# A change to a kernel

A Trainium2 kernel in Tile for eight cores. Each change is traced through the code before it is run; then its result is given, and at the end why.

## The inputs

From the reference program:

~~~python
kernel_name = 'mk_adaln_d1_jaxref_r8_8ffec9'
~~~

The reference program's inputs, by name, type and shape, before any split over the cores:

~~~text
L0_attn_hidden_states: bfloat16 [2, 512, 256]
L0_attn_Wq: bfloat16 [2048, 256]
L0_attn_Wk: bfloat16 [512, 256]
L0_attn_Wv: bfloat16 [512, 256]
L0_attn_Wo: bfloat16 [256, 2048]
L0_ffn_gate_w: bfloat16 [8, 256]
L0_ffn_w1: bfloat16 [704, 256]
L0_ffn_w3: bfloat16 [704, 256]
L0_ffn_w2: bfloat16 [256, 704]
L0_ffn_a1: bfloat16 [8, 16, 256]
L0_ffn_b1: bfloat16 [8, 704, 16]
L0_ffn_a3: bfloat16 [8, 16, 256]
L0_ffn_b3: bfloat16 [8, 704, 16]
L0_ffn_a2: bfloat16 [8, 16, 704]
L0_ffn_b2: bfloat16 [8, 256, 16]
L0_c: bfloat16 [2, 256]
L0_wmod: bfloat16 [256, 1536]
~~~

## The kernel

This version passes the check below. Lines that stand in the diff are not repeated here, as marked.

~~~python
import numpy as np
import concourse.bass as bass
import concourse.tile as tile
from concourse import mybir
from concourse.libnrt import (
    PhysicalAddress,
    get_dma_mask_from_physical,
    logical_to_physical_core_id,
)
BF = mybir.dt.bfloat16
F32 = mybir.dt.float32
U32 = mybir.dt.uint32
FR = mybir.dt.float32r
ACT = mybir.ActivationFunctionType
OP = mybir.AluOpType
GROUP = [list(range(8))]
REGIONS = ((0, 32, 2.0 ** -17), (32, 512, 2.0 ** -52))
def input_shard_spec():
    all8 = ("core_a", "core_b", "hbm")
    four = ("core_b", "hbm")
    return {
        "L0_attn_hidden_states": ("core_a", None, None),
        "L0_attn_Wq": (four, None),
        "L0_attn_Wk": (four, None),
        "L0_attn_Wv": (four, None),
        "L0_attn_Wo": (None, four),
        "L0_c": ("core_a", None),
        "L0_ffn_w1": (all8, None),
        "L0_ffn_w3": (all8, None),
        "L0_ffn_w2": (all8, None),
        "L0_ffn_a1": (all8, None, None),
        "L0_ffn_a3": (all8, None, None),
        "L0_ffn_a2": (all8, None, None),
        "L0_ffn_b1": (None, all8, None),
        "L0_ffn_b3": (None, all8, None),
        "L0_ffn_b2": (None, all8, None),
    }
# ... lines 38 to 44 stand in the diff
    mine = [e for e in range(16) if free >> e & 1][:n]
    assert len(mine) == n
    return sum(1 << e for e in mine)
def _reduce_scatter_sends(tc, cc, recv_sem, dst, src):
    for arm in tc.SwitchCoreId([mybir.EngineType.Pool], n=128):
        r = arm.logical % 8
        chip = arm.logical - r
        taken, out = 0, []
        for j in range(4):
            peer = chip + (r // 4) * 4 + j
            ph = logical_to_physical_core_id(peer, arm.node_id_4)
            pa = PhysicalAddress.from_phys(ph)
            m = _engines(arm.pa.phys, ph, taken, 4)
            taken |= m
            out.append(
                bass.RemoteDMATransfer(
                    dma_engine_mask=m,
                    srcs=[bass.Src(src[:, j, :])],
                    dsts=[bass.Dst(dst[:, r % 4, :], rid=pa.rid, pnc=pa.pnc, write_sem=recv_sem.sem)],
                )
            )
        cc.remote_dma_fused(out)
def kernel(tc, ins, outs):
    nc = tc.nc
    out = outs[0]
    X = ins["L0_attn_hidden_states"]
    pid = nc.sync.partition_id()
    rope_dram = nc.inline_tensor(_rope_table(), name="rope_tab")
    with tc.sbuf_pool(name="const", bufs=1) as cp:
        ident = cp.tile([128, 128], BF, name="ident")
        identf = cp.tile([128, 128], F32, name="identf")
        expid = cp.tile([128, 128], F32, name="expid")
        xs = cp.tile([128, 4, 256], BF, name="xs")
        xown = cp.tile([128, 256], BF, name="xown")
        wq = cp.tile([128, 4, 256], BF, name="wq")
        wkv = cp.tile([128, 2, 256], BF, name="wkv")
        wo = cp.tile([128, 2, 512], BF, name="wo")
        cT = cp.tile([128, 2], BF, name="cT")
        wmod = cp.tile([128, 2, 1536], BF, name="wmod")
        rope = cp.tile([128, 2, 512], F32, name="rope")
        gw = cp.tile([8, 256], BF, name="gw")
        w2a2 = cp.tile([48, 704], BF, name="w2a2")
        w1a1 = cp.tile([104, 256], BF, name="w1a1")
        w3a3 = cp.tile([104, 256], BF, name="w3a3")
        b1b2 = cp.tile([120, 8, 16], BF, name="b1b2")
        b3 = cp.tile([88, 8, 16], BF, name="b3")
        mine = cp.tile([128, 912], BF, name="mine")
        w13T = cp.tile([128, 4, 768], BF, name="w13T")
        a13T = cp.tile([128, 4, 128], BF, name="a13T")
        w2T = cp.tile([128, 6, 256], BF, name="w2T")
        a2T = cp.tile([128, 6, 128], BF, name="a2T")
        bT = cp.tile([128, 2, 768], BF, name="bT")
        b2T = cp.tile([128, 256], BF, name="b2T")
        recv = cp.tile([128, 4, 256], F32, name="recv")
# ... lines 99 to 118 stand in the diff
        nc.scalar.dma_start(out=wmod[:, :, 0:512], in_=wm[:, :, 0:512])
        nc.sync.dma_start(out=wkv[:, 0, :], in_=ins["L0_attn_Wk"][:, :])
        nc.sync.dma_start(out=wkv[:, 1, :], in_=ins["L0_attn_Wv"][:, :])
        nc.sync.dma_start(out=wq[:], in_=ins["L0_attn_Wq"][:, :].rearrange("(b p) d -> p b d", p=128))
        nc.scalar.dma_start(out=rope[:], in_=rope_dram[:, :, :])
        nc.sync.dma_start(out=w1a1[0:88, :], in_=ins["L0_ffn_w1"][:, :])
        nc.gpsimd.dma_start(out=w1a1[88:104, :], in_=ins["L0_ffn_a1"][0, :, :])
        nc.sync.dma_start(out=w3a3[0:88, :], in_=ins["L0_ffn_w3"][:, :])
        nc.gpsimd.dma_start(out=w3a3[88:104, :], in_=ins["L0_ffn_a3"][0, :, :])
        nc.sync.dma_start(out=w2a2[0:32, :], in_=ins["L0_ffn_w2"][:, :])
        nc.gpsimd.dma_start(out=w2a2[32:48, :], in_=ins["L0_ffn_a2"][0, :, :])
        nc.sync.dma_start(out=b1b2[0:88], in_=ins["L0_ffn_b1"][:, :, :].rearrange("e f r -> f e r"))
        nc.gpsimd.dma_start(out=b1b2[88:120], in_=ins["L0_ffn_b2"][:, :, :].rearrange("e o r -> o e r"))
        nc.sync.dma_start(out=b3[:], in_=ins["L0_ffn_b3"][:, :, :].rearrange("e f r -> f e r"))
        nc.sync.dma_start(out=wmod[:, :, 512:1536], in_=wm[:, :, 512:1536])
# ... lines 134 to 155 stand in the diff
            nc.scalar.activation(ce[:], cT[:], ACT.Exp, scale=-1.0)
            nc.vector.tensor_scalar(ce[:], ce[:], 1.0, None, op0=OP.add)
            nc.vector.reciprocal(ce[:], ce[:])
            nc.vector.tensor_tensor(scf[:], ce[:], cT[:], op=OP.mult)
            nc.vector.tensor_copy(sc[:, 0, :], scf[:])
            nc.vector.tensor_tensor(sc[:, 1, :], scf[:], sc[:, 0, :], op=OP.subtract)
            def mod_cols(pm, vs):
# ... lines 163 to 232 stand in the diff
            for g in range(2):
# ... lines 234 to 341 stand in the diff
                cc.wait_inc(sr, 16, acquire=[recv[:]])
# ... lines 343 to 351 stand in the diff
            z2 = wk.tile([128, 256], F32, name="z2")
            hT2 = wk.tile([128, 2, 128], BF, name="hT2")
            hT2l = wk.tile([128, 2, 128], BF, name="hT2l")
# ... lines 355 to 374 stand in the diff
            ixf = wk.tile([128, 2], F32, name="ixf")
            w0 = wk.tile([128, 2], F32, name="w0")
            nc.vector.tensor_copy(lg[:], pl[:])
# ... lines 378 to 388 stand in the diff
            mkT = wk.tile([128, 2, 128], BF, name="mkT")
            pt = ps.tile([128, 2, 128], BF, name="pt2", tag="m", bufs=2)
            for s in range(2):
                nc.tensor.transpose(pt[:, s, :], mk[:, s, :], ident[:])
# ... lines 393 to 431 stand in the diff
                cc.wait_inc(sf, inc, acquire=[every[:]])
            nc.sync.dma_start(out=out[:, :, :].rearrange("b (t p) d -> p (b t) d", p=128), in_=every[:])
~~~

## The check

Each version is built for the chip and then run in the instruction-level simulator with its race detector on. The run must end, and the outputs must be finite and agree with the reference within bounds. A version can fail by a data race, a semaphore race, a deadlock, NaN or inf, wrong values, a read of memory that it has not written, or a refusal by the build. The simulator fills memory that was never written with NaN and refuses most reads of bytes that still belong to an earlier tile. Tile gives a tile its slot at its first write; tiles of one tag take their slots in the order in which the code first writes them, while other ready work may be reordered; a deadlock over slots is found when the kernel is built.

## Change 1, to the kernel above

~~~diff
--- before.py
+++ after.py
@@ -38,7 +38,8 @@
 def _rope_table():
     inv = 1.0 / 10000.0 ** (np.arange(0, 64, 2, dtype=np.float32) / 64)
     fr = (np.arange(512, dtype=np.float32)[:, None] * inv[None, :]).T
-    both = np.stack([np.tile(np.cos(fr), (4, 1)), np.tile(np.sin(fr), (4, 1))], 1)
+    cos, sin = np.cos(fr), np.sin(fr)
+    both = np.stack([np.concatenate([cos, cos] * 2), np.concatenate([-sin, sin] * 2)], 1)
     return np.ascontiguousarray(both.astype(np.float32))
 def _engines(src, dst, taken, n):
     free = get_dma_mask_from_physical(src, dst) & ~taken
@@ -99,20 +100,29 @@
         every = cp.tile([128, 8, 256], BF, name="every")
         part = cp.tile([128, 4, 256], F32, name="part")
         yfin = cp.tile([128, 256], BF, name="yfin")
-        gab = cp.tile([128, 256], F32, name="gab")
-        gbb = cp.tile([128, 256], F32, name="gbb")
+        gg = cp.tile([128, 2, 256], F32, name="gg")
         x1 = cp.tile([128, 256], F32, name="x1")
         modT = cp.tile([128, 12], F32, name="modT")
         hT = cp.tile([128, 2, 2, 512], BF, name="hT")
-        wqT = cp.tile([128, 2, 2, 2, 2, 2, 32], BF, name="wqT")
-        wkT = cp.tile([128, 2, 2, 2, 2, 32], BF, name="wkT")
+        wqT = cp.tile([128, 2, 4, 2, 2, 64], BF, name="wqT")
+        wkT = cp.tile([128, 2, 2, 2, 64], BF, name="wkT")
         wvT = cp.tile([128, 2, 128], BF, name="wvT")
         woT = cp.tile([128, 4, 256], BF, name="woT")
         gT = cp.tile([128, 2, 8], BF, name="gT")
         vx = cp.tile([128, 4, 2, 192], FR, name="vx")
         vlo = cp.tile([128, 4, 2, 64], BF, name="vlo")
         aT = cp.tile([128, 4, 2, 512], BF, name="aT")
-        k1 = cp.tile([128, 2, 512], F32, name="k1")
+        kT = cp.tile([128, 512], F32, name="kT")
+        nc.scalar.preload_act_table_set("natural_log_exp_and_others")
+        nc.gpsimd.memset(identf[:], 1.0)
+        nc.gpsimd.affine_select(out=identf[:], in_=identf[:], compare_op=OP.is_equal, fill=0.0, base=0, pattern=[[-1, 128]], channel_multiplier=1)
+        nc.gpsimd.tensor_copy(ident[:], identf[:])
+        ones = cp.tile([128, 8, 64], F32, name="ones")
+        eps = cp.tile([128, 1], F32, name="eps")
+        nc.vector.memset(eps[:], 1e-5)
+        nc.vector.memset(ones[:], 1.0)
+        for o in (0, 128):
+            nc.vector.tensor_copy(vx[:, :, :, o:o + 64].rearrange("p t g d -> p (t g) d"), ones[:])
         nc.sync.dma_start(out=xs[:], in_=X[0, :, :].rearrange("(t p) d -> p t d", p=128))
         nc.scalar.dma_start(out=cT[:], in_=ins["L0_c"][0, :].rearrange("(k p) -> p k", p=128), allow_slow_non_contiguous=True)
         wm = ins["L0_wmod"][:, :].rearrange("(k p) n -> p k n", p=128)
@@ -134,22 +144,13 @@
         nc.sync.dma_start(out=wo[:], in_=ins["L0_attn_Wo"][:, :].rearrange("(b p) c -> p b c", p=128))
         nc.gpsimd.dma_start(out=gw[:], in_=ins["L0_ffn_gate_w"][:, :])
         nc.sync.dma_start(out=xown[:], in_=X[0, bass.ds((pid % 4) * 128, 128), :])
-        nc.gpsimd.memset(identf[:], 1.0)
-        nc.gpsimd.affine_select(out=identf[:], in_=identf[:], compare_op=OP.is_equal, fill=0.0, base=0, pattern=[[-1, 128]], channel_multiplier=1)
-        nc.gpsimd.tensor_copy(ident[:], identf[:])
-        ones = cp.tile([128, 64], F32, name="ones")
-        nc.gpsimd.memset(ones[:], 1.0)
-        for t in range(4):
-            for g in range(2):
-                for o in (0, 128):
-                    nc.gpsimd.tensor_copy(vx[:, t, g, o:o + 64], ones[:])
         nc.gpsimd.iota(expid[:], pattern=[[1, 8], [0, 16]], base=0, channel_multiplier=0, allow_small_or_imprecise_dtypes=True)
         nc.gpsimd.memset(w13T[:, :, 704:768], 0.0)
         nc.gpsimd.memset(bT[:, :, 704:768], 0.0)
         nc.gpsimd.memset(mine[:, 240:288], 0.0)
         with tc.psum_pool(name="ps", bufs=1) as ps, tc.sbuf_pool(name="wk", bufs=2) as wk:
-            def small(shape, dt=F32):
-                return ps.tile(shape, dt, name="qp", tag="qp", bufs=2)
+            def bank(shape, dt=F32):
+                return ps.tile(shape, dt, name="b", tag="b", bufs=4)
             ce = wk.tile([128, 2], F32, name="ce")
             sc = wk.tile([128, 2, 2], BF, name="sc")
             scf = wk.tile([128, 2], F32, name="scf")
@@ -163,70 +164,73 @@
                 for v in vs:
                     for kk in range(4):
                         nc.tensor.matmul(pm[:, v:v + 1], lhsT=wmod[:, kk % 2, v * 128:(v + 1) * 128], rhs=sc[:, kk // 2, kk % 2:kk % 2 + 1], start=(kk == 0), stop=(kk == 3))
-            def mod_bcast(pg, c0):
+            def mod_bcast(dst, c0):
                 for kk in range(4):
-                    nc.tensor.matmul(pg[:, 0:256], lhsT=sc[:, kk // 2, kk % 2:kk % 2 + 1].broadcast_to([128, 128]), rhs=wmod[:, kk % 2, c0:c0 + 256], start=(kk == 0), stop=(kk == 3))
-            pm = small([128, 512])
-            mod_cols(pm, range(4))
-            nc.vector.tensor_copy(modT[:, 0:2], pm[:, 0:2])
-            nc.vector.tensor_scalar(modT[:, 2:4], pm[:, 2:4], 1.0, None, op0=OP.add)
+                    nc.tensor.matmul(dst, lhsT=sc[:, kk // 2, kk % 2:kk % 2 + 1].broadcast_to([128, 128]), rhs=wmod[:, kk % 2, c0:c0 + 256], start=(kk == 0), stop=(kk == 3))
             st = wk.tile([128, 4, 6], F32, name="st")
             mv = wk.tile([128, 4, 2], F32, name="mv")
             rs = wk.tile([128, 4], F32, name="rs")
+            nm = wk.tile([128, 4], F32, name="nm")
             z = wk.tile([128, 4, 256], F32, name="z", bufs=1)
             for t in range(4):
                 nc.vector.bn_stats(st[:, t, :], xs[:, t, :])
                 nc.vector.bn_aggr(mv[:, t, :], st[:, t, :])
-            nc.vector.tensor_scalar(rs[:], mv[:, :, 1], 1e-5, None, op0=OP.add)
-            nc.scalar.activation(rs[:], rs[:], ACT.Ln)
+            nc.scalar.activation(rs[:], mv[:, :, 1], ACT.Ln, bias=eps[:])
             nc.scalar.activation(rs[:], rs[:], ACT.Exp, scale=-0.5)
+            nc.vector.scalar_tensor_tensor(nm[:], mv[:, :, 0], -1.0, rs[:], op0=OP.mult, op1=OP.mult)
             for t in range(4):
-                eng = nc.vector if t % 2 == 0 else nc.gpsimd
-                eng.tensor_scalar(z[:, t, :], xs[:, t, :], mv[:, t, 0:1], rs[:, t:t + 1], op0=OP.subtract, op1=OP.mult)
-            pt = small([128, 2, 2, 128], BF)
+                if t % 2 == 0:
+                    nc.vector.tensor_scalar(z[:, t, :], xs[:, t, :], mv[:, t, 0:1], rs[:, t:t + 1], op0=OP.subtract, op1=OP.mult)
+                else:
+                    nc.scalar.activation(z[:, t, :], xs[:, t, :], ACT.Identity, bias=nm[:, t:t + 1], scale=rs[:, t:t + 1])
+            pm = bank([128, 512])
+            mod_cols(pm, range(4))
+            nc.vector.tensor_copy(modT[:, 0:2], pm[:, 0:2])
+            nc.vector.tensor_scalar(modT[:, 2:4], pm[:, 2:4], 1.0, None, op0=OP.add)
+            pt = bank([128, 2, 2, 128], BF)
             for k in range(2):
                 for w in range(2):
                     nc.tensor.transpose(pt[:, w, k], wkv[:, w, k * 128:(k + 1) * 128], ident[:])
-            for k in range(2):
-                for rep in range(2):
-                    nc.scalar.copy(wkT[:, k, :, :, rep, :], pt[:, 0, k, :].rearrange("p (g f d) -> p f g d", g=2, f=2))
+            pkw = pt[:, 0].rearrange("p k (g d) -> p k g d", g=2)
+            nc.scalar.copy(wkT[:, :, 0], pkw)
+            nc.scalar.copy(wkT[:, :, 1, :, 0:32], pkw[:, :, :, 32:64])
+            nc.scalar.copy(wkT[:, :, 1, :, 32:64], pkw[:, :, :, 0:32])
             nc.scalar.copy(wvT[:], pt[:, 1])
             for k in range(2):
-                pt = small([128, 4, 128], BF)
+                pt = bank([128, 4, 128], BF)
                 for b in range(4):
                     nc.tensor.transpose(pt[:, b, :], wq[:, b, k * 128:(k + 1) * 128], ident[:])
-                for g in range(2):
-                    for f in range(2):
-                        nc.scalar.copy(wqT[:, k, f, :, g, :, :], pt[:, 2 * g:2 * g + 2, :].rearrange("p q (e f d) -> p f q e d", e=2, f=2)[:, f])
+                pq = pt[:].rearrange("p b (e d) -> p (b e) d", e=2).rearrange("p (g a) d -> p a g d", g=2)
+                nc.scalar.copy(wqT[:, k, :, 0], pq)
+                nc.scalar.copy(wqT[:, k, :, 1, :, 0:32], pq[:, :, :, 32:64])
+                nc.scalar.copy(wqT[:, k, :, 1, :, 32:64], pq[:, :, :, 0:32])
             for k in range(2):
-                pt = small([128, 512])
+                pt = bank([128, 512])
                 for t in range(4):
                     nc.tensor.transpose(pt[:, t * 128:(t + 1) * 128], z[:, t, k * 128:(k + 1) * 128], identf[:])
                 hf = wk.tile([128, 512], F32, name="hf")
+                nc.scalar.activation(hT[:, 0, k, :], pt[:], ACT.Identity, scale=modT[:, 2 + k:3 + k], bias=modT[:, k:k + 1])
                 nc.vector.tensor_scalar(hf[:], pt[:], modT[:, 2 + k:3 + k], modT[:, k:k + 1], op0=OP.mult, op1=OP.add)
-                nc.scalar.copy(hT[:, 0, k, :], hf[:])
                 nc.vector.tensor_tensor(hT[:, 1, k, :], hf[:], hT[:, 0, k, :], op=OP.subtract)
-            def rope_pair(w, dst):
-                halves = []
+            def rope_pair(w, dst, add):
+                uv = []
                 for f in range(2):
-                    p = small([128, 512])
+                    p = bank([128, 512])
                     for k in range(4):
                         nc.tensor.matmul(p[:], lhsT=w(k % 2, f), rhs=hT[:, k // 2, k % 2, :], start=(k == 0), stop=(k == 3))
-                    halves.append(p)
-                m = wk.tile([128, 4, 512], F32, name="m", bufs=2)
-                nc.vector.tensor_tensor(m[:, 0], halves[0][:], rope[:, 0], op=OP.mult)
-                nc.vector.tensor_tensor(m[:, 1], halves[0][:], rope[:, 1], op=OP.mult)
-                nc.vector.tensor_tensor(m[:, 2], halves[1][:], rope[:, 1], op=OP.mult)
-                nc.vector.tensor_tensor(m[:, 3], halves[1][:], rope[:, 0], op=OP.mult)
-                nc.gpsimd.tensor_tensor(dst[:, 0], m[:, 0], m[:, 2], op=OP.subtract)
-                nc.gpsimd.tensor_tensor(dst[:, 1], m[:, 1], m[:, 3], op=OP.add)
-            def emit_q(quad):
-                q = wk.tile([128, 2, 512], F32, name="q", bufs=2)
-                rope_pair(lambda k, f: wqT[:, k, f, quad], q)
-                return q
-            rope_pair(lambda k, f: wkT[:, k, f], k1)
-            qs = [emit_q(0)]
-            pv = small([128, 4, 128])
+                    uv.append(p)
+                m = wk.tile([128, 2, 512], F32, name="m", bufs=2)
+                for f in range(2):
+                    nc.vector.tensor_tensor(m[:, f], uv[f][:], rope[:, f], op=OP.mult)
+                add.tensor_tensor(dst, m[:, 0], m[:, 1], op=OP.add)
+            def emit_q(a, add):
+                q = wk.tile([128, 512], F32, name="q", bufs=2)
+                rope_pair(lambda k, f: wqT[:, k, a, f], q[:], add)
+                qs[a] = q
+            qs = {}
+            rope_pair(lambda k, f: wkT[:, k, f], kT[:], nc.vector)
+            emit_q(0, nc.vector)
+            pv = bank([128, 4, 128])
             for t in range(4):
                 for k in range(4):
                     nc.tensor.matmul(pv[:, t, :], lhsT=hT[:, k // 2, k % 2, t * 128:(t + 1) * 128], rhs=wvT[:, k % 2, :], start=(k == 0), stop=(k == 3))
@@ -234,108 +238,118 @@
                 nc.scalar.copy(vx[:, :, g, 64:128], pv[:, :, 64 * g:64 * g + 64])
                 nc.vector.tensor_tensor(vlo[:, :, g, :], pv[:, :, 64 * g:64 * g + 64], vx[:, :, g, 64:128].bitcast(F32), op=OP.subtract)
             Ps = {}
-            def emit_scores(quad):
-                for j in range(4):
-                    n = 512 - 128 * j
-                    s = ps.tile([128, 4, 512], F32, name="s", tag="s", bufs=1)
-                    for f in range(2):
-                        for r in range(4):
-                            nc.tensor.matmul(s[:, r, 0:n], lhsT=k1[32 * r:32 * r + 32, f, 128 * j:128 * j + 128], rhs=qs[quad][32 * r:32 * r + 32, f, 128 * j:512], start=(f == 0), stop=(f == 1), tile_position=(32 * r, 0))
-                    p = wk.tile([128, 4, n], FR, name=f"P{j}", bufs=2)
-                    nc.scalar.activation(p[:], s[:, :, 0:n], ACT.Exp, scale=0.125)
-                    nc.gpsimd.affine_select(out=p[:, :, 0:128], in_=p[:, :, 0:128], compare_op=OP.is_ge, fill=0.0, base=0, pattern=[[0, 4], [1, 128]], channel_multiplier=-1)
-                    Ps[quad, j] = p
-            def emit_pv(quad, g):
-                c = 2 * g + quad
-                o = [ps.tile([128, 512], F32, name=f"o{e}", tag=f"o{e}", bufs=1) for e in range(2)]
+            def emit_scores(a, j):
+                n = 512 - 128 * j
+                s = ps.tile([128, 2, 512], F32, name="s", tag="s", bufs=2)
+                for e in range(2):
+                    nc.tensor.matmul(s[:, e, 0:n], lhsT=kT[64 * e:64 * e + 64, 128 * j:128 * j + 128], rhs=qs[a][64 * e:64 * e + 64, 128 * j:512], start=True, stop=True, tile_position=(64 * e, 0))
+                p = wk.tile([128, 2, n], FR, name=f"P{j}", bufs=2)
+                nc.scalar.activation(p[:], s[:, :, 0:n], ACT.Exp, scale=0.125)
+                nc.gpsimd.affine_select(out=p[:, :, 0:128], in_=p[:, :, 0:128], compare_op=OP.is_ge, fill=0.0, base=0, pattern=[[0, 2], [1, 128]], channel_multiplier=-1)
+                Ps[a, j] = p
+            def emit_pv(a):
+                o = [bank([128, 512]) for e in range(2)]
                 for j in range(4):
                     for e in range(2):
-                        nc.tensor.matmul(o[e][:, 128 * j:512], lhsT=vx[:, j, g, 64 - 64 * e:192 - 64 * e], rhs=Ps[quad, j][:, 2 * g + e, :], start=(j == 0), stop=False, skip_group_check=True)
+                        nc.tensor.matmul(o[e][:, 128 * j:512], lhsT=vx[:, j, e, 64 - 64 * e:192 - 64 * e], rhs=Ps[a, j][:, e, :], start=(j == 0), stop=False, skip_group_check=True)
                 for j in range(4):
-                    pb = Ps[quad, j][:].rearrange("p r n -> p (r n)").bitcast(BF).rearrange("p (r n two) -> p r n two", r=4, two=2)
+                    pb = Ps[a, j][:].rearrange("p r n -> p (r n)").bitcast(BF).rearrange("p (r n two) -> p r n two", r=2, two=2)
                     for e in range(2):
-                        nc.tensor.matmul(o[e][64 * e:64 * e + 64, 128 * j:512], lhsT=vlo[:, j, g, :], rhs=pb[:, 2 * g + e, :, 1], start=False, stop=(j == 3), tile_position=(0, 64 * e), skip_group_check=True)
+                        nc.tensor.matmul(o[e][64 * e:64 * e + 64, 128 * j:512], lhsT=vlo[:, j, e, :], rhs=pb[:, e, :, 1], start=False, stop=(j == 3), tile_position=(0, 64 * e), skip_group_check=True)
                 ld = wk.tile([128, 512], F32, name="ld")
                 rc = wk.tile([128, 512], F32, name="rc")
                 af = wk.tile([128, 512], F32, name="af")
                 for e in range(2):
-                    for a, b, sg in REGIONS:
-                        nc.vector.tensor_scalar(ld[64 * e:64 * e + 64, a:b], o[e][64 - 64 * e:128 - 64 * e, a:b], sg, 2.0 ** 63, op0=OP.mult, op1=OP.min)
+                    for lo, hi, sg in REGIONS:
+                        nc.vector.tensor_scalar(ld[64 * e:64 * e + 64, lo:hi], o[e][64 - 64 * e:128 - 64 * e, lo:hi], sg, 2.0 ** 63, op0=OP.mult, op1=OP.min)
                 nc.scalar.activation(rc[:], ld[:], ACT.Ln)
                 nc.scalar.activation(rc[:], rc[:], ACT.Exp, scale=-1.0)
                 for e in range(2):
-                    for a, b, sg in REGIONS:
-                        nc.vector.scalar_tensor_tensor(af[64 * e:64 * e + 64, a:b], o[e][64 * e:64 * e + 64, a:b], sg, rc[64 * e:64 * e + 64, a:b], op0=OP.mult, op1=OP.mult)
-                nc.scalar.copy(aT[:, c, 0], af[:])
-                nc.vector.tensor_tensor(aT[:, c, 1], af[:], aT[:, c, 0], op=OP.subtract)
-            emit_scores(0)
-            qs.append(emit_q(1))
-            emit_pv(0, 0)
-            emit_scores(1)
-            emit_pv(0, 1)
-            pm = small([128, 512])
-            mod_cols(pm, range(6, 10))
-            nc.vector.tensor_copy(modT[:, 6:8], pm[:, 6:8])
-            nc.vector.tensor_scalar(modT[:, 8:10], pm[:, 8:10], 1.0, None, op0=OP.add)
-            for dst, c0 in ((gab, 512), (gbb, 1280)):
-                pg = small([128, 512])
-                mod_bcast(pg, c0)
-                sgb = wk.tile([128, 256], F32, name="sgb")
-                nc.scalar.copy(dst[:], pg[:, 0:256])
-                nc.gpsimd.tensor_scalar(sgb[:], dst[:], 0.0, 2.0, op0=OP.is_ge, op1=OP.mult)
-                nc.gpsimd.tensor_scalar(sgb[:], sgb[:], -1.0, None, op0=OP.add)
-                nc.gpsimd.tensor_tensor(dst[:], dst[:], sgb[:], op=OP.mult)
-                nc.gpsimd.tensor_scalar(dst[:], dst[:], 0.25, None, op0=OP.max)
-                nc.gpsimd.tensor_tensor(dst[:], dst[:], sgb[:], op=OP.mult)
-            for b in range(2):
-                pt = small([128, 4, 128], BF)
-                for c in range(4):
-                    nc.tensor.transpose(pt[:, c, :], wo[:, b, c * 128:(c + 1) * 128], ident[:])
-                nc.vector.tensor_copy(woT[:, :, 128 * b:128 * b + 128], pt[:])
-            pt = small([128, 912], BF)
-            for c in range(6):
-                n = 128 if c < 5 else 64
-                nc.tensor.transpose(pt[0:n, 48 * c:48 * c + 48], w2a2[:, 128 * c:128 * c + n], ident[0:48, 0:48])
-            for k in range(2):
-                nc.tensor.transpose(pt[:, 288 + 104 * k:392 + 104 * k], w1a1[:, 128 * k:128 * k + 128], ident[0:104, 0:104])
-                nc.tensor.transpose(pt[:, 496 + 104 * k:600 + 104 * k], w3a3[:, 128 * k:128 * k + 128], ident[0:104, 0:104])
-            nc.tensor.transpose(pt[:, 704:824], b1b2[:].rearrange("p e r -> p (e r)"), ident[0:120, 0:120])
-            nc.tensor.transpose(pt[:, 824:912], b3[:].rearrange("p e r -> p (e r)"), ident[0:88, 0:88])
-            nc.vector.tensor_copy(mine[:, 0:240], pt[:, 0:240])
-            nc.vector.tensor_copy(mine[0:64, 240:288], pt[0:64, 240:288])
-            nc.vector.tensor_copy(mine[:, 288:912], pt[:, 288:912])
-            pt = small([128, 2, 8], BF)
-            for k in range(2):
-                nc.tensor.transpose(pt[:, k, :], gw[:, 128 * k:128 * k + 128], ident[0:8, 0:8])
-            nc.vector.tensor_copy(gT[:], pt[:])
-            m13 = mine[:, 288:704].rearrange("p (c f) -> p c f", c=4)
-            m2 = mine[:, 0:288].rearrange("p (c f) -> p c f", c=6)
-            with tc.collective(replica_groups=GROUP, shared_outs=[w13T[:], a13T[:], w2T[:], a2T[:], bT[:], b2T[:]], sems=1) as cc:
-                (sw,) = cc.sems
-                inc = 0
-                inc += cc.remote_dma_broadcast_einops(w13T[:, :, 0:704], m13[:, :, 0:88], remote_sem=sw, repeat="R p c f -> S p c (R f)")
-                inc += cc.remote_dma_broadcast_einops(a13T[:], m13[:, :, 88:104], remote_sem=sw, repeat="R p c f -> S p c (R f)")
-                inc += cc.remote_dma_broadcast_einops(w2T[:], m2[:, :, 0:32], remote_sem=sw, repeat="R p c f -> S p c (R f)")
-                inc += cc.remote_dma_broadcast_einops(a2T[:], m2[:, :, 32:48], remote_sem=sw, repeat="R p c f -> S p c (R f)")
-                inc += cc.remote_dma_broadcast_einops(bT[:, 0, 0:704], mine[:, 704:792], remote_sem=sw, repeat="R p f -> S p (R f)")
-                inc += cc.remote_dma_broadcast_einops(bT[:, 1, 0:704], mine[:, 824:912], remote_sem=sw, repeat="R p f -> S p (R f)")
-                inc += cc.remote_dma_broadcast_einops(b2T[:], mine[:, 792:824], remote_sem=sw, repeat="R p f -> S p (R f)")
-                cc.wait_inc(sw, inc, acquire=[w13T[:], a13T[:], w2T[:], a2T[:], bT[:], b2T[:]])
-            pp = [small([128, 2, 256]) for _ in range(2)]
-            first = [True, True]
-            def emit_o(c, last):
-                for i in range(4):
-                    for v in range(2):
-                        nc.tensor.matmul(pp[i // 2][:, i % 2, :], lhsT=aT[:, c, v, 128 * i:128 * i + 128], rhs=woT[:, c, :], start=first[i // 2], stop=last and v == 1, skip_group_check=True)
-                        first[i // 2] = False
-            emit_o(0, False)
-            emit_pv(1, 0)
-            emit_o(2, False)
-            emit_pv(1, 1)
-            emit_o(1, False)
-            emit_o(3, True)
-            nc.vector.tensor_copy(part[:, 0:2, :], pp[0][:])
-            nc.scalar.copy(part[:, 2:4, :], pp[1][:])
+                    for lo, hi, sg in REGIONS:
+                        nc.vector.scalar_tensor_tensor(af[64 * e:64 * e + 64, lo:hi], o[e][64 * e:64 * e + 64, lo:hi], sg, rc[64 * e:64 * e + 64, lo:hi], op0=OP.mult, op1=OP.mult)
+                nc.scalar.copy(aT[:, a, 0], af[:])
+                nc.vector.tensor_tensor(aT[:, a, 1], af[:], aT[:, a, 0], op=OP.subtract)
+            def emit_ffn_weights():
+                pt = bank([128, 912], BF)
+                for c in range(6):
+                    n = 128 if c < 5 else 64
+                    nc.tensor.transpose(pt[0:n, 48 * c:48 * c + 48], w2a2[:, 128 * c:128 * c + n], ident[0:48, 0:48])
+                for k in range(2):
+                    nc.tensor.transpose(pt[:, 288 + 104 * k:392 + 104 * k], w1a1[:, 128 * k:128 * k + 128], ident[0:104, 0:104])
+                    nc.tensor.transpose(pt[:, 496 + 104 * k:600 + 104 * k], w3a3[:, 128 * k:128 * k + 128], ident[0:104, 0:104])
+                nc.tensor.transpose(pt[:, 704:824], b1b2[:].rearrange("p e r -> p (e r)"), ident[0:120, 0:120])
+                nc.tensor.transpose(pt[:, 824:912], b3[:].rearrange("p e r -> p (e r)"), ident[0:88, 0:88])
+                nc.vector.tensor_copy(mine[:, 0:240], pt[:, 0:240])
+                nc.vector.tensor_copy(mine[0:64, 240:288], pt[0:64, 240:288])
+                nc.vector.tensor_copy(mine[:, 288:912], pt[:, 288:912])
+                m13 = mine[:, 288:704].rearrange("p (c f) -> p c f", c=4)
+                m2 = mine[:, 0:288].rearrange("p (c f) -> p c f", c=6)
+                with tc.collective(replica_groups=GROUP, shared_outs=[w13T[:], a13T[:], w2T[:], a2T[:], bT[:], b2T[:]], sems=1) as cc:
+                    (sw,) = cc.sems
+                    inc = 0
+                    inc += cc.remote_dma_broadcast_einops(w13T[:, :, 0:704], m13[:, :, 0:88], remote_sem=sw, repeat="R p c f -> S p c (R f)")
+                    inc += cc.remote_dma_broadcast_einops(a13T[:], m13[:, :, 88:104], remote_sem=sw, repeat="R p c f -> S p c (R f)")
+                    inc += cc.remote_dma_broadcast_einops(w2T[:], m2[:, :, 0:32], remote_sem=sw, repeat="R p c f -> S p c (R f)")
+                    inc += cc.remote_dma_broadcast_einops(a2T[:], m2[:, :, 32:48], remote_sem=sw, repeat="R p c f -> S p c (R f)")
+                    inc += cc.remote_dma_broadcast_einops(bT[:, 0, 0:704], mine[:, 704:792], remote_sem=sw, repeat="R p f -> S p (R f)")
+                    inc += cc.remote_dma_broadcast_einops(bT[:, 1, 0:704], mine[:, 824:912], remote_sem=sw, repeat="R p f -> S p (R f)")
+                    inc += cc.remote_dma_broadcast_einops(b2T[:], mine[:, 792:824], remote_sem=sw, repeat="R p f -> S p (R f)")
+                    cc.wait_inc(sw, inc, acquire=[w13T[:], a13T[:], w2T[:], a2T[:], bT[:], b2T[:]])
+            def emit_wo():
+                for b in range(2):
+                    pt = bank([128, 4, 128], BF)
+                    for a in range(4):
+                        nc.tensor.transpose(pt[:, a, :], wo[:, b, :].rearrange("p (g a d) -> p a g d", g=2, a=4)[:, a], ident[:])
+                    nc.vector.tensor_copy(woT[:, :, 128 * b:128 * b + 128], pt[:])
+                pt = bank([128, 2, 8], BF)
+                for k in range(2):
+                    nc.tensor.transpose(pt[:, k, :], gw[:, 128 * k:128 * k + 128], ident[0:8, 0:8])
+                nc.vector.tensor_copy(gT[:], pt[:])
+            def emit_mod():
+                pm = bank([128, 512])
+                mod_cols(pm, range(6, 10))
+                nc.vector.tensor_copy(modT[:, 6:8], pm[:, 6:8])
+                nc.vector.tensor_scalar(modT[:, 8:10], pm[:, 8:10], 1.0, None, op0=OP.add)
+                pg = bank([128, 2, 256])
+                mod_bcast(pg[:, 0, :], 512)
+                mod_bcast(pg[:, 1, :], 1280)
+                sg = wk.tile([128, 2, 256], F32, name="sg", bufs=1)
+                nc.scalar.copy(gg[:], pg[:])
+                nc.vector.tensor_scalar(sg[:], gg[:], 0.0, 2.0, op0=OP.is_ge, op1=OP.mult)
+                nc.vector.scalar_tensor_tensor(gg[:], gg[:], -1.0, gg[:], op0=OP.mult, op1=OP.max)
+                nc.vector.tensor_scalar(gg[:], gg[:], 0.25, None, op0=OP.max)
+                nc.vector.scalar_tensor_tensor(gg[:], sg[:], -1.0, gg[:], op0=OP.add, op1=OP.mult)
+            def emit_gb():
+                for c in range(6):
+                    nc.gpsimd.tensor_tensor(w2T[:, c, :], w2T[:, c, :], gg[:, 1, :], op=OP.mult)
+                nc.gpsimd.tensor_tensor(b2T[:], b2T[:], gg[:, 1, :], op=OP.mult)
+            for a in range(4):
+                for j in range(4):
+                    emit_scores(a, j)
+                    if j == 0 and a < 3:
+                        emit_q(a + 1, nc.gpsimd)
+                if a == 0:
+                    emit_ffn_weights()
+                if a == 1:
+                    emit_wo()
+                if a == 2:
+                    emit_mod()
+                    pp = [bank([128, 2, 256]) for _ in range(2)]
+                    first = [True, True]
+                    def emit_o(c):
+                        for i in range(4):
+                            for v in range(2):
+                                nc.tensor.matmul(pp[i // 2][:, i % 2, :], lhsT=aT[:, c, v, 128 * i:128 * i + 128], rhs=woT[:, c, :], start=first[i // 2], stop=(c == 3 and v == 1), skip_group_check=True)
+                                first[i // 2] = False
+                if a == 3:
+                    emit_gb()
+                    for c in range(3):
+                        emit_o(c)
+                emit_pv(a)
+            emit_o(3)
+            ga2 = gg[:, 0:1, :].broadcast_to([128, 2, 256])
+            nc.vector.tensor_tensor(part[:, 0:2, :], pp[0][:], ga2, op=OP.mult)
+            nc.vector.tensor_tensor(part[:, 2:4, :], pp[1][:], ga2, op=OP.mult)
             with tc.collective(replica_groups=GROUP, shared_outs=[recv[:]], sems=1, alternate_barrier_sems=True) as cc:
                 (sr,) = cc.sems
                 _reduce_scatter_sends(tc, cc, sr, recv, part)
@@ -343,9 +357,8 @@
         with tc.psum_pool(name="ps2", bufs=1, reuse_waits="tile") as ps, tc.sbuf_pool(name="wk2", bufs=2) as wk:
             rsum = wk.tile([128, 2, 256], F32, name="rsum")
             nc.vector.tensor_tensor(rsum[:], recv[:, 0:2, :], recv[:, 2:4, :], op=OP.add)
-            nc.vector.tensor_tensor(x1[:], rsum[:, 0, :], rsum[:, 1, :], op=OP.add)
-            nc.vector.tensor_tensor(x1[:], x1[:], gab[:], op=OP.mult)
-            nc.vector.tensor_tensor(x1[:], x1[:], xown[:], op=OP.add)
+            nc.vector.tensor_tensor(x1[:], rsum[:, 0, :], xown[:], op=OP.add)
+            nc.vector.tensor_tensor(x1[:], x1[:], rsum[:, 1, :], op=OP.add)
             st = wk.tile([128, 6], F32, name="st2")
             mv = wk.tile([128, 2], F32, name="mv2")
             rs = wk.tile([128, 1], F32, name="rs2")
@@ -355,20 +368,31 @@
             hT2f = wk.tile([128, 2, 128], F32, name="hT2f")
             nc.vector.bn_stats(st[:], x1[:])
             nc.vector.bn_aggr(mv[:], st[:])
-            nc.vector.tensor_scalar(rs[:], mv[:, 1:2], 1e-5, None, op0=OP.add)
-            nc.scalar.activation(rs[:], rs[:], ACT.Ln)
+            nc.scalar.activation(rs[:], mv[:, 1:2], ACT.Ln, bias=eps[:])
             nc.scalar.activation(rs[:], rs[:], ACT.Exp, scale=-0.5)
             nc.vector.tensor_scalar(z2[:], x1[:], mv[:, 0:1], rs[:], op0=OP.subtract, op1=OP.mult)
             pt = ps.tile([128, 2, 128], F32, name="pt", tag="m", bufs=2)
             for k in range(2):
                 nc.tensor.transpose(pt[:, k, :], z2[:, k * 128:(k + 1) * 128], identf[:])
             for k in range(2):
+                nc.scalar.activation(hT2[:, k, :], pt[:, k, :], ACT.Identity, scale=modT[:, 8 + k:9 + k], bias=modT[:, 6 + k:7 + k])
                 nc.vector.tensor_scalar(hT2f[:, k, :], pt[:, k, :], modT[:, 8 + k:9 + k], modT[:, 6 + k:7 + k], op0=OP.mult, op1=OP.add)
-            nc.vector.tensor_copy(hT2[:], hT2f[:])
             nc.vector.tensor_tensor(hT2l[:], hT2f[:], hT2[:], op=OP.subtract)
             pl = ps.tile([128, 8], F32, name="pl", tag="m", bufs=2)
             for k in range(4):
                 nc.tensor.matmul(pl[:], lhsT=(hT2, hT2l)[k // 2][:, k % 2, :], rhs=gT[:, k % 2, :], start=(k == 0), stop=(k == 3))
+            pu = ps.tile([128, 2, 128], F32, name="pu", tag="m", bufs=2)
+            for w in range(2):
+                for k in range(2):
+                    nc.tensor.matmul(pu[:, w], lhsT=a13T[:, 2 * w + k, :], rhs=hT2[:, k, :], start=(k == 0), stop=(k == 1))
+            h2 = [hT2[:, k, :].unsqueeze(1).broadcast_to([128, 2, 128]) for k in range(2)]
+            hh = [[ps.tile([128, 2, 2, 128], F32, name=f"h{w}{cp2}", tag=f"h{w}{cp2}", bufs=1) for cp2 in range(3)] for w in range(2)]
+            for cp2 in range(3):
+                for w in range(2):
+                    for c in range(2):
+                        f0 = 128 * (2 * cp2 + c)
+                        for k in range(2):
+                            nc.tensor.matmul(hh[w][cp2][:, c], lhsT=w13T[:, 2 * w + k, f0:f0 + 128], rhs=h2[k], start=(c == 0 and k == 0), stop=False, skip_group_check=True)
             lg = wk.tile([128, 8], F32, name="lg")
             mx = wk.tile([128, 8], F32, name="mx")
             ix = wk.tile([128, 8], U32, name="ix")
@@ -378,11 +402,6 @@
             nc.vector.max(mx[:], lg[:])
             nc.vector.max_index(ix[:], mx[:], lg[:])
             nc.vector.tensor_copy(ixf[:], ix[:, 0:2])
-            nc.vector.tensor_tensor(w0[:, 1:2], mx[:, 1:2], mx[:, 0:1], op=OP.subtract)
-            nc.scalar.activation(w0[:, 1:2], w0[:, 1:2], ACT.Exp)
-            nc.vector.tensor_scalar(w0[:, 0:1], w0[:, 1:2], 1.0, None, op0=OP.add)
-            nc.vector.reciprocal(w0[:, 0:1], w0[:, 0:1])
-            nc.vector.tensor_tensor(w0[:, 1:2], w0[:, 1:2], w0[:, 0:1], op=OP.mult)
             mk = wk.tile([128, 2, 128], BF, name="mk")
             for s in range(2):
                 nc.vector.tensor_scalar(mk[:, s, :], expid[:], ixf[:, s:s + 1], 2.0, op0=OP.is_equal, op1=OP.mult)
@@ -393,39 +412,33 @@
             nc.vector.tensor_copy(mkT[:], pt[:])
             um = wk.tile([128, 2, 2, 128], BF, name="um")
             for w in range(2):
-                pu = ps.tile([128, 128], F32, name="pu", tag="m", bufs=2)
-                for k in range(2):
-                    nc.tensor.matmul(pu[:], lhsT=a13T[:, 2 * w + k, :], rhs=hT2[:, k, :], start=(k == 0), stop=(k == 1))
-                for s in range(2):
-                    nc.vector.tensor_tensor(um[:, w, s, :], pu[:], mkT[:, s, :], op=OP.mult)
+                nc.vector.tensor_tensor(um[:, w], pu[:, w].unsqueeze(1).broadcast_to([128, 2, 128]), mkT[:], op=OP.mult)
+            nc.vector.tensor_tensor(w0[:, 1:2], mx[:, 1:2], mx[:, 0:1], op=OP.subtract)
+            nc.scalar.activation(w0[:, 1:2], w0[:, 1:2], ACT.Exp)
+            nc.vector.tensor_scalar(w0[:, 0:1], w0[:, 1:2], 1.0, None, op0=OP.add)
+            nc.vector.reciprocal(w0[:, 0:1], w0[:, 0:1])
+            nc.vector.tensor_tensor(w0[:, 1:2], w0[:, 1:2], w0[:, 0:1], op=OP.mult)
             act = wk.tile([128, 6, 256], BF, name="act", bufs=1)
-            h2 = [hT2[:, k, :].unsqueeze(1).broadcast_to([128, 2, 128]) for k in range(2)]
             for cp2 in range(3):
-                hh = [ps.tile([128, 2, 2, 128], F32, name=f"h{w}", tag=f"h{w}", bufs=2) for w in range(2)]
                 for w in range(2):
                     for c in range(2):
                         f0 = 128 * (2 * cp2 + c)
-                        for k in range(2):
-                            nc.tensor.matmul(hh[w][:, c], lhsT=w13T[:, 2 * w + k, f0:f0 + 128], rhs=h2[k], start=(k == 0), stop=False)
-                        nc.tensor.matmul(hh[w][:, c], lhsT=bT[:, w, f0:f0 + 128], rhs=um[:, w], start=False, stop=True)
+                        nc.tensor.matmul(hh[w][cp2][:, c], lhsT=bT[:, w, f0:f0 + 128], rhs=um[:, w], start=False, stop=True, skip_group_check=True)
                 sl = wk.tile([128, 2, 2, 128], BF, name="sl")
-                nc.scalar.activation(sl[:], hh[0][:], ACT.Silu)
-                nc.vector.tensor_tensor(act[:, 2 * cp2:2 * cp2 + 2, :], sl[:].rearrange("p c s t -> p c (s t)"), hh[1][:].rearrange("p c s t -> p c (s t)"), op=OP.mult)
+                nc.scalar.activation(sl[:], hh[0][cp2][:], ACT.Silu)
+                nc.vector.tensor_tensor(act[:, 2 * cp2:2 * cp2 + 2, :], sl[:].rearrange("p c s t -> p c (s t)"), hh[1][cp2][:].rearrange("p c s t -> p c (s t)"), op=OP.mult)
             pvt = ps.tile([128, 256], F32, name="pvt", tag="m", bufs=2)
             for c in range(6):
                 nc.tensor.matmul(pvt[:], lhsT=a2T[:, c, :], rhs=act[:, c, :], start=(c == 0), stop=(c == 5))
             vm = wk.tile([128, 2, 128], BF, name="vm")
             nc.vector.tensor_tensor(vm[:].rearrange("p s t -> p (s t)"), pvt[:], mkT[:].rearrange("p s t -> p (s t)"), op=OP.mult)
-            po = [ps.tile([128, 256], F32, name=f"po{s}", tag=f"po{s}") for s in range(2)]
+            po = [ps.tile([128, 256], F32, name=f"po{s}", tag=f"h{s}0", bufs=1) for s in range(2)]
             for s in range(2):
                 for c in range(6):
                     nc.tensor.matmul(po[s][:], lhsT=act[:, c, 128 * s:128 * s + 128], rhs=w2T[:, c, :], start=(c == 0), stop=False)
                 nc.tensor.matmul(po[s][:], lhsT=vm[:, s, :], rhs=b2T[:], start=False, stop=True)
-            t0 = wk.tile([128, 256], F32, name="t0")
-            nc.vector.tensor_scalar(t0[:], po[0][:], w0[:, 0:1], None, op0=OP.mult)
-            nc.vector.scalar_tensor_tensor(t0[:], po[1][:], w0[:, 1:2], t0[:], op0=OP.mult, op1=OP.add)
-            nc.vector.tensor_tensor(t0[:], t0[:], gbb[:], op=OP.mult)
-            nc.vector.tensor_tensor(yfin[:], t0[:], x1[:], op=OP.add)
+            nc.vector.scalar_tensor_tensor(x1[:], po[0][:], w0[:, 0:1], x1[:], op0=OP.mult, op1=OP.add)
+            nc.vector.scalar_tensor_tensor(yfin[:], po[1][:], w0[:, 1:2], x1[:], op0=OP.mult, op1=OP.add)
             with tc.collective(replica_groups=GROUP, shared_outs=[every[:]], sems=1) as cc:
                 (sf,) = cc.sems
                 inc = cc.remote_dma_broadcast_einops(every[:], yfin[:], remote_sem=sf, repeat="R p f -> S p R f")
~~~

### Trace

1. Inventory of the diff, in order.
- `_rope_table`: plane 0 is cos ×4, plane 1 is `[-sin, sin]*2`.
- Const pool: `gg` replaces `gab`/`gbb`; `wqT`, `wkT` and `kT` are reshaped; `eps` and a larger `ones` are new; identity setup moves earlier; there is a table preload.
- PSUM pool `ps`: tag `b` with 4 bufs, tag `s` with 2.
- LayerNorm: eps as an Ln bias, `nm`, half of `z` on ScalarE.
- Weight transposes, rope, scores and PV regrouped by `a`.
- FFN weights and their collective move to a==0. Gates are folded into `part`, `w2T` and `b2T`.
- Pool `ps2`: six `h{w}{cp2}` tags, `pu` early, `po` on tags `h00`/`h10`.

2. PSUM space. First pool: `b` is at most [128,512] F32 = 2048 B (912 bf16 = 1824 B), so 4 banks. `s` is [128,2,512] F32 = 4096 B = 2 banks, ×2 = 4. Total 8 of 8. Second pool: `m` takes 2 banks and six `h` tiles of 2·2·128·4 = 2048 B take 6. Total 8. `po` reuses `h00` and `h10`, so it adds nothing. Both fit exactly.

3. SBUF. `wqT` grows from 2 KiB to 4 KiB and `ones` to 2 KiB, while `kT` shrinks by 2 KiB, and `m`, `q` and the `P{j}` tiles halve with 2 bufs each. The net is a decrease.

4. Rope. `fr` is (32,512), so four stacked copies give 128 rows. `wkT[:, :, 1, :, 0:32]` takes source 32:64, and 32:64 takes 0:32, giving the half-swapped projection. Rows d<32: x1·cos + x2·(−sin); rows d≥32: x2·cos + x1·sin. This equals the old subtract/add pair. `m[:, f]` uses `rope[:, f]`, so the signs land on the swapped plane.

5. Head mapping. `wq` block b holds heads 2b and 2b+1. `pq` merges (b e) into 8 heads with stride 64, then splits g=2, a=4. Shape [128,4,2,64] equals `wqT[:, k, :, 0]`, at most three free dims. So `qs[a]` rows 64e.. hold head 4e+a, and `kT` rows 64e.. hold kv head e. Trip a=0: heads 0 and 4. Trip a=3: heads 3 and 7. `vx[:, j, e, 64-64e:192-64e]` is [v, ones] for e=0 and [ones, v] for e=1, so values sit in rows 64e and sums in the other half, as `ld` and `af` read them. `woT` uses `(g a d)` with [:, a], so its rows are g·64+d of head 4g+a, matching `aT[:, a]`.

6. Is the transpose input `wo...[:, a]`, of shape [128,2,64], legal? It cannot be flattened, since g steps 256 elements. The Trainium skill's TensorE page gives a transpose as a matmul of data against identity, and this code gives stationary operands several free dims (`wkT[:, k, f]`). Partition remains dim 0. The builder's own shape test is not visible, so a small doubt remains. `preload_act_table_set` is likewise not defined in the printed code.

7. Scores and bank conflicts. Row tiles (0,0) and (64,0) may run together. Do they write one bank? `s[:, e, 0:n]` has e stride 2048 B, so e=0 and e=1 use different banks. The PSUM page forbids different row tiles only within one bank. n runs 512, 384, 256, 128, and `q[:, 128j:512]` has the same width. The next trip's tile with the same slot waits for the Exp that reads it. Closed.

8. Slots of tag `b`. Rope takes two, released after the `m` products. At a=2: `pm`, `pg`, then `pp` is created but not written. `emit_pv(2)` first writes two `o` tiles. At a=3 `emit_o(0)` first writes `pp[0]` and `pp[1]`, then `emit_pv(3)` needs two more. Live there: pp 2 plus o 2 = 4. Can `o` of a=2 be freed? Its last readers are the `af` products; `emit_o(2)` needs only `aT[:, 2]`, derived from them. No cycle. The `pp` tiles stay live through `emit_o(3)`, with no other request for `b` after pv(3).

9. Slots of `q` and `P`. `emit_q(a+1)` needs the slot of q(a−1), whose scores all precede it. `P{j}` of a+1 reuses the buffer of a−1, already read in `emit_pv(a-1)`. `s` with 2 bufs has only the Exp as reader. No cycle.

10. Accumulation bits. `pp[i // 2]`: the first matmul has start, and the second column half finds its bits clear and overwrites. `pg`: the second group starts after the first stopped. `hh`: start only at c=0, k=0. c=1, k=0 overwrites because the bank's bits were cleared, and k=1 and the later `bT` matmul add. `pu`: w=1, k=0 clears the bank after w=0 has ended in program order. Could it pass w=0, k=1, which waits on `hT2[:, 1]`? Both write one tile and bank on TensorE, where matmuls complete in program order by the TensorE page; whether the scheduler swaps them rests on its same-bank queue ordering, which keeps them in order.

11. `ps2` tag `m`: pt, pl, pu, pt2, pvt. `pl` is freed by the `lg` copy, so pt2 gets a slot while `pu` is held. mkT then lets `um` free `pu`, and pvt follows. `po` waits for `hh[0][0]` (Silu) and `hh[1][0]` (act product), both earlier than its `act` input. No cycle.

12. Gates. sg = 2·(g≥0); `(gg*-1) max gg` = |g|; max 0.25; (sg−1)·|g|. Same clamp. `gg[:, 0]` varies along the output columns and is equal on all partitions, so scaling `part` before the sum is linear, provided the four peers share one batch; `recv` groups by `r // 4`, and hidden states and c both shard on core_a. `w2T` is [f, c, output], so multiplying by `gg[:, 1, :]` scales outputs; `b2T` likewise. The bf16 rounding of the product is a small relative error.

13. Is the in-place GpSimd write of `w2T` ordered against remote writes? `cc.wait_inc(sw, inc, acquire=[... w2T[:], ... b2T[:]])` stands at a==0, before `emit_gb` at a==3. All seven increments are summed into `inc`, and nothing sends into `w2T` again. `gg` is written in `emit_mod` at a==2. The sends precede the wait on every core and read only `mine`, built on each core from its own DMAs, PE transposes, copies and a memset, so moving the collective earlier likely makes no cross-core cycle.

14. First writers. `eps` has a memset before any Ln. `ones` fills `vx` at 0:64 and 128:192, and (t g) merges with stride 192. Copies of `pv` fill 64:128. `kT` is written whole by the rope add. `nm` = −mean·rs serves odd t. `hT[:, 0]` from ScalarE and `hf` from VectorE both read `pt`; Tile orders two engines on one bank. GpSimd touches only `m`, `q`, `P`, `w2T`, `b2T`, `gg` and constants, never PSUM. Each VectorE product takes at most one PSUM tensor, for example `pp`×`gg`, `pu`×`mkT`, `po`×scalar+`x1`.

15. Tail: x1 = rsum0 + xown + rsum1, already gated; then po0·w0 + x1, then po1·w1. The order matches the old sum.

16. Weighing: no fault was found. The riskiest new access is the in-place scaling of `w2T` after remote delivery, closed by the `wait_inc` with acquire. The remaining doubt is the builder's acceptance of the strided transpose input and the preload. The forecast is a pass.

Verdict before the run: it passes the check (chance of passing: 82 in 100).

### Result

The version was refused by the build.

~~~text
AssertionError: matmul: the stationary operand (lhsT) lowers to [[1024, 128], [256, 2], [1, 64]], which must be a [K, M] pattern with exactly one free dimension (got 3 dims including the partition dim); slice or rearrange lhsT so its free dims merge (the compiler back end: "RHS AP can only have one free dimension")
~~~

## Trying a fix

The message's pattern belongs to `lhsT`. `wo` is `[128, 2, 512]`, so its partition step is 1024 elements. In `emit_wo`, `"p (g a d) -> p a g d"` with `g=2`, `a=4` gives `d` 64 elements and `g` a step of 4·64 = 256; `[:, a]` leaves `[256, 2], [1, 64]`. A transpose hands its data over as `lhsT`. The two dims merge only if the first steps by 64, so the build refuses. Change 1 set this off by replacing a contiguous slice of 128 columns. Step 6 saw the stride but compared it with `wkT[:, k, f]`, whose `[64, 2], [1, 64]` does merge, as does `wqT[:, k, a, f]`. No other printed stationary operand has the gap. The repair must supply columns that merge into one free dim while keeping the head order; an SBUF copy does so and leaves the full transposes as they stand.

~~~diff
--- before.py
+++ after.py
@@ -298,7 +298,9 @@
             def emit_wo():
                 for b in range(2):
+                    wop = wk.tile([128, 4, 128], BF, name="wop")
+                    nc.vector.tensor_copy(wop[:].rearrange("p a (g d) -> p a g d", g=2), wo[:, b, :].rearrange("p (g a d) -> p a g d", g=2, a=4))
                     pt = bank([128, 4, 128], BF)
                     for a in range(4):
-                        nc.tensor.transpose(pt[:, a, :], wo[:, b, :].rearrange("p (g a d) -> p a g d", g=2, a=4)[:, a], ident[:])
+                        nc.tensor.transpose(pt[:, a, :], wop[:, a, :], ident[:])
                     nc.vector.tensor_copy(woT[:, :, 128 * b:128 * b + 128], pt[:])
                 pt = bank([128, 2, 8], BF)
~~~

Each `wop[:, a, :]` is one run of 128 elements, ordered g·64+d, so the stationary operand has one free dim and `woT` keeps the rows that `aT[:, a]` needs. The copy has three free dims on both sides, like the `wqT` copies. The new tag costs 2 KiB per partition, less than the halved `m` frees, and no PSUM. The chief risk is a fault in code after `emit_wo`, which the refused build had not reached. Chance of passing: 83 in 100.

The patched version passed the check.

The run confirms that contiguous `wop[:, a, :]` slices are accepted and that the code after `emit_wo`, which the refused build had not reached, passes as well; the patched version was not run on a chip. The patch cures the fault and keeps the whole head regrouping. It gives up 2 KiB of SBUF per partition and adds two VectorE copies, one for each `b`. The printed code shows no other place to mend.

## Why change 1 failed

The deciding rule comes from the build's message: a stationary operand is `[K, M]` with exactly one free dimension, counted after free dims that run into each other have merged. It holds for a transpose too, whose data operand is checked as `lhsT`. Before the change these lines were safe because `wo[:, b, c * 128:(c + 1) * 128]` was one contiguous run. The refusal comes in the build, before any run.

On a chip. The build refuses this version, so no program exists and nothing reaches a chip.

The trace in hindsight. Step 6 went wrong. It reached the right operand, noted that it "cannot be flattened, since g steps 256 elements", and then let it through because "this code gives stationary operands several free dims (`wkT[:, k, f]`)". That precedent was not computed: its two remaining dims are contiguous and lower to one. The strides alone separate the two cases.

Step 14 lists what GpSimd touches and leaves out the memsets of `w13T`, `bT` and `mine`. All three are in SBUF, so its conclusion that GpSimd never touches PSUM holds.

Step 15 says "The order matches the old sum", which is false. The old code added `rsum[:, 0, :]` and `rsum[:, 1, :]`, scaled by `gab` and then added `xown`, and it added `x1` last, after both expert terms. The new code adds `xown` between the two halves and starts the expert sum from `x1`. The sums are equal in exact arithmetic, but the rounding can differ; this has no part in the refusal, and the patched version, which keeps the new order, passed.

Step 16 demoted the deciding point to a "remaining doubt".

To carry over. When a change regroups the columns fed to a matmul or transpose as stationary operand, write out step and count of each free dim after slicing and check that they merge into one; compute the same for any operand cited as precedent.
